# A change to a kernel

A Trainium2 kernel in raw Bass. Each change is traced through the code before it is run; then its result is given, and at the end why.

## The inputs

From the reference program:

~~~python
kernel_name = 'mk_flamingo_gated_d2_seqx_r8_c8ef26'
~~~

The reference program's inputs, by name, type and shape:

~~~text
x: float32 [64, 64, 128]
ctx_2048: float32 [64, 64, 256]
mask_BxS2_if0: int32 [64, 64]
g_xattn: float32 [2]
g_ffn: float32 [2]
L0_xattn_w_qkv: float32 [384, 128]
L0_xattn_w_proj: float32 [128, 128]
L0_xattn_b_proj: float32 [128]
L0_ffn_gate_w: float32 [128, 8]
L0_ffn_sh_gate: float32 [128, 256]
L0_ffn_sh_up: float32 [128, 256]
L0_ffn_sh_down: float32 [256, 128]
L0_ffn_rt_gate: float32 [8, 128, 256]
L0_ffn_rt_up: float32 [8, 128, 256]
L0_ffn_rt_down: float32 [8, 256, 128]
L1_xattn_W_in: float32 [128, 128]
L1_xattn_b_in: float32 [128]
L1_xattn_g_res: float32 [128]
L1_xattn_g_init: float32 [256]
L1_ffn_router_w: float32 [8, 128]
L1_ffn_router_b: float32 [8]
L1_ffn_expert_w: float32 [8, 128, 128]
L1_ffn_expert_b: float32 [8, 128]
~~~

## The kernel

This version passes the check below. Parts that the changes do not touch are left out, as marked.

~~~python
from contextlib import ExitStack
import numpy as np
import concourse.bass as bass
from concourse import mybir
F32 = mybir.dt.float32
F16 = mybir.dt.float16
BF16 = mybir.dt.bfloat16
I32 = mybir.dt.int32
U32 = mybir.dt.uint32
ALU = mybir.AluOpType
ACT = mybir.ActivationFunctionType
AX = mybir.AxisListType
ds = bass.ds
P = 128
# ... lines 15 to 23 left out
        self.par, self.slot = n % 2, n % 4
# ... lines 25 to 56 left out
def flamingo_gated_two_layers(nc, x, ctx_k, ctx_v_swapped, consts, gates, w_qkv, w_proj, b_proj, gate_w,
                              sh_gate_up, sh_down, rt_gate_up, rt_down, patch_mask, w_in, b_in, g_res, g_init,
                              router_w, router_b, expert_w, expert_b, out):
    NT = x.shape[1] // P
    D = P
# ... lines 62 to 64 left out
    E = 8
# ... lines 66 to 77 left out
    with ExitStack() as ctx:
        def sb(name, shape, dt=F32):
            return ctx.enter_context(nc.sbuf_tensor(name, shape, dt))
# ... lines 81 to 89 left out
        identf, upper, ones, decay, exp_no, exp_no8, tile_start, patch_no, place_no, regions, in_group = (
            cst[:, o:o + w] for o, w in zip(CO, CW))
        ident16 = sb("ident16", [P, P], F16)
# ... lines 93 to 95 left out
        tgate = sb("tgate", [P, 4])
# ... lines 97 to 105 left out
        stack = sb("stack", [P, 2, 3, H + 1, 32], F16)
        qc = sb("qc", [P, G, P], F16)
        ktp = sb("ktp", [P, 4, 9 * P], F16)
# ... lines 109 to 111 left out
        negm = sb("negm", [P, 2, HG, G], F16)
        mT = sb("mT", [H, 2, P], F16)
        qbd = arena[:, 0:4 * G * HG * P // 2].bitcast(F16).rearrange("p (s g h t) -> p s g h t", s=4, g=G, h=HG)
# ... lines 115 to 133 left out
        before = sb("before", [P, 1, E], BF16)
# ... lines 135 to 153 left out
        rdn = sb("rdn", [P, E * FF])
        sg = oS
        squares = pexp
        hact = pexp.rearrange("p (c i) t -> p c i t", c=2)
        zeros = sb("zeros", [P, SPARE * DW])
        xs = sb("xs", [P, 4, DW])
        xsT = sb("xsT", [P, 2, P])
        act2T = spare[:, 0:2 * FF].rearrange("p (s f) -> p s f", s=2)
        YS = sb("YS", [P, 4, D])
        ssk = sb("ssk", [P, NT])
        ssv = sb("ssv", [P, 2, NT])
        crms = sb("crms", [P, NT])
        ginit4 = sb("ginit4", [P, CT * D])
        binB4 = sb("binB4", [P, CT * D])
        pm_i = sb("pm_i", [SEQ, SEQ], I32)
        ends16 = sb("ends16", [SEQ, 2, SEQ], BF16)
        pm = sb("pm", [SEQ, 4, SEQ])
        pcmp = ktp[0:SEQ].rearrange("p s x -> p (s x)")[:, 0:SEQ * SEQ].bitcast(BF16).rearrange("p (a b) -> p a b", a=SEQ)
        winT = sb("winT", [P, D])
        gres = sb("gres", [P, 1])
# ... lines 174 to 180 stand in the diff
        two_eps = sb("two_eps", [P, 2])
        minus = sb("minus", [P, 2])
        halves = sb("halves", [P, 2])
        ve2 = sb("ve2", [P, 2])
        xr = sb("xr", [P, 2, D])
        xrT = sb("xrT", [P, 2, P])
        str_ = sb("str_", [P, 2, 6])
        rstdr = sb("rstdr", [P, NT])
        mv2 = sb("mv2", [P, 2, 2])
        xnT4 = sb("xnT4", [P, 4, P])
        hn, hnT = on, onT
        hp = sg
        dp = pexp[:, 0:2, :]
        late_sg = spare[:, 512:512 + 2 * 512].rearrange("p (i t) -> p i t", i=2)
        def shared_act(c, i):
            return pexp[:, 2 * (c % 2) + i, :] if c < EARLY else pexp[:, 2 + i, :]
        def shared_sg(c, i):
            return sg[:, i, :] if c < EARLY else late_sg[:, i, :]
        def gate_bank(c, i):
            return 2 * i if c < EARLY else 4
        def down_bank(c):
            return 4 + c % 2 if c < EARLY else 6
        pick = zeros[:, 0:2 * CT * P].rearrange("p (s t) -> p s t", s=2)
        plug = XNT[:, 0:NT * SEQ]
        DP = CV
        lg1 = sb("lg1", [P, 2, E])
# ... lines 207 to 214 stand in the diff
        sorted_y = nc.dram_tensor("sorted_y", (NS * P, D), F32).ap()
        plugs = nc.dram_tensor("plugs", (NT * PAIRS, SEQ), F32).ap()
        PS = ctx.enter_context(nc.psum_tensor("PS", [P, 8, 512], F32))
        def parts(par, w, col, step, width):
            pitch = (H + 1) * 32
            flat = stack[:, par].rearrange("p w h c -> p (w h c)")[:, w * pitch:]
            if w == 2:
                return flat[:, 0:H * 32].rearrange("p (h c) -> p h c", c=32)[:, :, col:col + width]
            rows = flat[:, col:col + 2 * (pitch + step)].rearrange("p (w x) -> p w x", w=2)
            return rows[:, :, 0:H * 32].rearrange("p w (h c) -> p w h c", c=32)[:, :, :, 0:width]
        def twice_over(src):
            return src.unsqueeze(2).to_broadcast([P, H, 2, HD])
        def own_half(slot):
            return ktp[:, slot].rearrange("p (b x) -> p b x", b=2)[:, :, 0:G * P].rearrange("p b (g t) -> p b g t", g=G)[:, :, :, 0:SEQ]
        def ctx_half(slot):
            skewed = ktp[:, slot, SEQ:SEQ + 2 * 7 * SEQ].rearrange("p (b k t) -> p b k t", b=2, t=SEQ)
            return skewed[:, :, 0:7:2, :]
        def by_seq(bank):
            return bank.rearrange("p (g b t) -> p b g t", g=G, b=2)
        def bank16(b):
            return PS[:, b, :].bitcast(F16)
# ... lines 236 to 248 left out
        S = {n: sem("a_" + n) for n in names.split()}
# ... lines 250 to 256 left out
        late_in = sem("late_in")
        late_ready = sem("late_ready")
        shd_ready = sem("shd_ready")
        bias_ready = sem("bias_ready")
# ... lines 261 to 349 left out
                    sp.wait_ge(S["e_kept"], d.done())
                    sp.dma_start(sorted_y[ds(d.t * P, P)], YS[:, d.slot, :]).then_inc(stored[d.slot], 16)
            walk(sp, NS, 7, load_and_store)
            def store_out(stage):
                o = stage(12)
                if o:
                    sp.wait_ge(S["l_out_ready"], o.done())
                    sp.dma_start(out[:, o.cols(D)], X[:, o.cols(D)]).then_inc(out_done, 16)
            walk(sp, NT, 12, store_out)
            sp.wait_ge(out_done, 16 * NT)
        @block.gpsimd
        def _(pool):
            credit(pool, ("rstd_ready", 1), ("var_eps", 1), ("bias_added", 1), ("v_spread", 1),
                   ("v_half", 1), ("r_copied", 1), ("r_var_eps", 1),
                   ("r_kept", 1))
            quad_credit(pool, ("k_score", 1), ("k_summed", 3))
            credit(pool, *((n, 1) for n in "l_x2 l_vars l_roots l_means l_shifts l_added".split()))
            pool.memset(halfneg[:], -0.5)
            pool.memset(epsc[:], EPS)
            pool.memset(two_eps[:, 0:1], EPS * EPS / (1 + EPS))
# ... lines 370 to 375 stand in the diff
            pool.memset(stack[:, :, 1:3, 0:H, 24:25], 1.0)
# ... lines 377 to 383 stand in the diff
                l, f, a, m, c, k, e, o = (stage(i) for i in (0, 1, 4, 7, 9, 13, 14, 16))
                if m:
                    pool.wait_ge(S["r_moments"], m.done())
                    pool.tensor_tensor(ve2[:, m.par:m.par + 1], mv2[:, m.par, 1:2], epsc[:], ALU.add)\
                        .then_inc(S["r_var_eps"], 1)
                    pool.tensor_copy(mvr[:, ds(m.t, 1)], mv2[:, m.par, 0:1])
                    pool.wait_ge(S["r_var_eps"], m.done())
                    pool.tensor_tensor(rstdr[:, ds(m.t, 1)], ve2[:, m.par:m.par + 1], halfneg[:], ALU.pow)\
                        .then_inc(S["r_copied"], 1)
                if a:
                    arrived(pool, cv_in, a)
                    pool.wait_ge(S["v_kept"], a.done())
                    pool.wait_ge(S["averaged"], a.freed(4, 3))
                    if f:
                        pool.wait_ge(S["bias_added"], f.freed(back=1))
                    for half in range(2):
                        if half:
                            pool.wait_ge(S["v_half"], a.done())
                            if a.t > 12:
                                pool.wait_ge(scattered, 16 * (a.t - 12))
                        rows = slice(64 * half, 64 * half + 64)
# ... lines 405 to 410 left out
                if l:
                    pool.wait_ge(S["moments"], l.done())
                    pool.tensor_tensor(ve[:, l.par:l.par + 1], mv[:, l.par, 1:2], epsc[:], ALU.add)\
# ... lines 414 to 417 left out
                if f:
# ... lines 419 to 422 left out
                    pool.tensor_tensor(xt, xt, bproj[:], ALU.add).then_inc(S["bias_added"], 1)
# ... lines 424 to 426 left out
                if k and k.slot == 3:
                    pool.wait_ge(S["k_faded"], k.quad_done())
                    pool.tensor_scalar(XN2[:, 4 * k.quad:4 * k.quad + 4, D], faded[:], 0.5, 0.5, ALU.mult, ALU.add)\
                        .then_inc(S["k_score"], 1)
                if e and e.slot == 3 and e.t < NT - 1:
                    pool.wait_ge(S["k_ranked"], e.quad_done())
                    pool.tensor_tensor(pairs[:], onehot[:, 0:2, :], onehot[:, 2:4, :], ALU.add).then_inc(S["k_summed"], 1)
                    pool.wait_ge(S["k_summed"], e.quad_done(3, 0))
                    pool.tensor_tensor(four[:], pairs[:, 0:1, :], pairs[:, 1:2, :], ALU.add).then_inc(S["k_summed"], 1)
                    pool.wait_ge(S["k_summed"], e.quad_done(3, 1))
                    pool.tensor_tensor(before[:], before[:], four[:], ALU.add).then_inc(S["k_summed"], 1)
# ... lines 438 to 444 left out
                if l and 2 <= l.n < 12:
                    for dst, src in late_loads[2 * l.n - 4:2 * l.n - 2]:
                        pool.dma_start(dst[:], src).then_inc(late_in, 16)
# ... lines 448 to 455 left out
            for q in range(PAIRS):
                rows = slice(SEQ * q, SEQ * q + SEQ)
                pool.dma_start(plug[rows].rearrange("p (t s) -> p t s", t=NT),
                               plugs.rearrange("(t q) s -> q t s", q=PAIRS)[q:q + 1].to_broadcast([SEQ, NT, SEQ]))\
# ... lines 460 to 465 left out
            pool.tensor_tensor(crms[:], ssk[:], ssv[:, 1, :], ALU.add).then_inc(crms_step, 1)
            pool.wait_ge(crms_step, 1)
            pool.tensor_scalar(crms[:], crms[:], 0.5 / D, EPS, ALU.mult, ALU.add).then_inc(crms_step, 1)
            pool.wait_ge(crms_step, 2)
            pool.tensor_tensor(crms[:], crms[:], halfneg[:].to_broadcast([P, NT]), ALU.pow).then_inc(crms_step, 1)
# ... lines 471 to 479 left out
            def last_step(stage):
                x, v, f, a = (stage(i) for i in (0, 2, 4, 6))
                if x:
# ... lines 483 to 487 left out
                    pool.tensor_tensor(X[:, x.cols(D)], X[:, x.cols(D)], XN2[:, x.t, 0:D], ALU.add)\
                        .then_inc(S["l_x2"], 1)
                if v or a:
                    turn = v.done() if v else a.done() + 4
                    both = slice(0 if v else 1, 2 if a else 1)
# ... lines 493 to 499 left out
                    pool.tensor_tensor(vv[:, par, both], mm[:, par, both, 1], two_eps[:, both], ALU.add)\
                        .then_inc(S["l_vars"], 1)
                    pool.tensor_tensor(nm[:, par, both], mm[:, par, both, 0], minus[:, both], ALU.mult)\
# ... lines 503 to 508 left out
                    pool.tensor_tensor(shifts[:, par, both], nm[:, par, both], roots[:, par, both], ALU.mult)\
                        .then_inc(S["l_shifts"], 1)
                if f:
# ... lines 512 to 514 left out
                    pool.tensor_tensor(X[:, f.cols(D)], X[:, f.cols(D)], DP[:, f.cols(D)], ALU.add)\
# ... lines 516 to 518 left out
        def _(act):
# ... lines 520 to 523 left out
            credit(act, ("h_gated", 2), ("e_turned_kept", 1), ("e_gated", 1), ("e_act_kept", 1), ("c_hp_ready", 1),
                   ("l_hn_ready", 1), ("l_hnT_kept", 1), ("l_normed", 1), ("l_xnT_kept", 1), ("l_mask_kept", 1))
            act.wait_ge(consts_in, 32)
            nc.scalar.activation(tgate[:], gate[:], ACT.Tanh).then_inc(gates_ready, 1)
            def ctx_hi(f):
                arrived(act, ck_in, f)
                act.wait_ge(S["ctx_turned"], f.freed())
                nc.scalar.copy(parts(f.par, 2, 8, 0, 16).rearrange("p h (c d) -> p h c d", c=2),
# ... lines 532 to 537 left out
            def step(stage):
                l, f, s, w, b, n, c, k = (stage(i) for i in (0, 1, 2, 4, 5, 7, 9, 12))
                if n:
                    act.wait_ge(S["projected"], n.freed())
                    act.wait_ge(S["on_turned"], n.done())
                    nc.scalar.copy(onT[:, n.par, :], PS[:, 6, 0:P]).then_inc(S["on_kept"], 1)
                if s:
                    act.wait_ge(S["q_spread"], s.freed(back=1))
                    act.wait_ge(S["qk_turned"], s.done())
                    nc.scalar.copy(qc[:], bank16(5)[:, 0:512].rearrange("p (g t) -> p g t", g=G))\
# ... lines 548 to 550 left out
                if f:
                    act.wait_ge(S["qkv_done"], f.freed())
                    act.wait_ge(S["xnT_done"], f.done())
                    nc.scalar.copy(xnT[:, f.par, :], PS[:, 4, 0:P]).then_inc(S["xnT_kept"], 1)
                if b:
                    exp_chunk(b, 1)
                if s:
                    act.wait_ge(S["ctx_turned"], s.done())
                    last = nc.scalar.copy(ctx_half(s.slot), by_seq(bank16(6)[:, 0:512]))
                    last.then_inc(S["ctx_kept"], 1)
                if w:
# ... lines 562 to 564 left out
                    nc.scalar.copy(mT[:, w.par, :], bank16(6)[0:H, 7 * P:8 * P]).then_inc(S["max_kept"], 1)
                if f:
# ... lines 567 to 570 left out
                    last = nc.scalar.copy(hi, qk.unsqueeze(3).to_broadcast([P, 2, H, 2, HD]))
                    last.then_inc(S["hi_ready"], 1)
                    nc.scalar.copy(XN2[:, ds(f.t, 1), 0:D], PS[:, 4, 3 * P:4 * P].unsqueeze(1)).then_inc(S["v_kept"], 1)
                if b:
                    exp_chunk(b, 2)
                if c:
                    act.wait_ge(S["r_routed"], c.freed())
                    act.wait_ge(S["r_xnT_done"], c.done())
                    nc.scalar.copy(xrT[:, c.par, :], PS[:, 6, 2 * P:3 * P])
                    nc.scalar.copy(XNT[:, c.cols(P)], PS[:, 6, 2 * P:3 * P]).then_inc(S["r_xnT_kept"], 1)
# ... lines 581 to 586 left out
                if b:
                    act.wait_ge(S["o_turned"], b.freed())
                    act.wait_ge(S["averaged"], b.done(4, 3))
                    nc.scalar.copy(oS[:, b.par, :], PS[:, 7, :]).then_inc(S["o_kept"], 1)
                if k and k.slot == 3:
                    act.wait_ge(S["k_choice"], k.quad_done(5, 0))
                    act.wait_ge(S["k_score"], k.quad_freed())
                    nc.scalar.activation(faded[:], top[:], ACT.Tanh, scale=0.5).then_inc(S["k_faded"], 1)
            def shared_gate(c, i):
                act.wait_ge(S["h_lifted"], Tile(c).done(2, i))
                act.wait_ge(S["h_acted"], Tile(c).freed(2, i, back=2))
                nc.scalar.activation(shared_sg(c, i), PS[:, gate_bank(c, i), :], ACT.Silu).then_inc(S["h_gated"], 1)
            def scaled_by_gate(w, k):
                nc.scalar.activation(w, w, ACT.Copy, scale=tgate[:, k:k + 1]).then_inc(late_ready, 1)
            def gates_in_drain(k):
                if k == 5:
                    act.wait_ge(S["o_turned"], Tile(NT - 1).done())
                    shared_gate(0, 0)
                elif k == 6:
                    shared_gate(0, 1)
# ... lines 607 to 613 stand in the diff
                    scaled_by_gate(rdn[:, 512:1024], 2)
                elif k == 9:
                    shared_gate(2, 1)
                    scaled_by_gate(rdn[:, 1024:1536], 2)
                elif k == 10:
                    shared_gate(3, 0)
                    scaled_by_gate(rdn[:, 1536:2048], 2)
                elif k == 11:
                    shared_gate(3, 1)
            walk(act, NT, 12, step, lambda: act.wait_ge(ck_in[2], 16), drain=gates_in_drain)
            act.wait_ge(S["h_acted"], Tile(EARLY - 1).done(2, 1))
            def sorted_step(stage):
                l, f, s, a = stage(0), stage(2), stage(3), stage(4)
                if s:
                    act.wait_ge(S["e_acted"], s.freed())
                    act.wait_ge(S["e_lifted"], s.done())
                    nc.scalar.activation(sg[:, s.par, 0:FF], PS[:, 2 + s.par, 0:FF], ACT.Silu,
                                         scale=xs[:, s.slot, D:DW]).then_inc(S["e_gated"], 1)
                if f:
                    act.wait_ge(S["e_lifted"], f.freed())
                    act.wait_ge(S["e_turned"], f.done())
                    nc.scalar.copy(xsT[:, f.par, :], PS[:, f.par, 0:P]).then_inc(S["e_turned_kept"], 1)
                if a:
                    act.wait_ge(S["e_down"], a.freed())
                    act.wait_ge(S["e_act_turned"], a.done())
                    nc.scalar.copy(act2T[:, a.par, :], PS[:, 4 + a.par, 0:FF]).then_inc(S["e_act_kept"], 1)
# ... lines 640 to 663 left out
            def last_step(stage):
                l, f, n, b, m = (stage(i) for i in (3, 4, 7, 8, 10))
                if l:
                    act.wait_ge(S["l_hnT_done"], l.freed())
                    act.wait_ge(S["l_shifts"], l.done())
                    nc.scalar.activation(hn[:, l.par, :], X[:, l.cols(D)], ACT.Identity,
                                         bias=shifts[:, l.par, 0:1], scale=roots[:, l.par, 0:1]).then_inc(S["l_hn_ready"], 1)
                if n:
                    act.wait_ge(S["l_xnT_done"], n.freed())
                    act.wait_ge(S["l_shifts"], n.done() + 4)
                    nc.scalar.activation(xn[:, n.par, :], X[:, n.cols(D)], ACT.Identity, bias=shifts[:, n.par, 1:2],
                                         scale=roots[:, n.par, 1:2]).then_inc(S["l_normed"], 1)
                if f:
                    act.wait_ge(S["l_mixed"], f.freed())
                    act.wait_ge(S["l_hnT_done"], f.done())
                    nc.scalar.copy(hnT[:, f.par, :], PS[:, 0, 0:P]).then_inc(S["l_hnT_kept"], 1)
                if b:
                    if not (b.turn is None and b.n < 2):
                        act.wait_ge(S["l_masked"], b.freed(back=4))
                    act.wait_ge(S["l_xnT_done"], b.done())
                    nc.scalar.copy(xnT4[:, b.slot, :], PS[:, 2, 0:P]).then_inc(S["l_xnT_kept"], 1)
# ... lines 685 to 691 stand in the diff
            credit(dve, ("stats", 1), ("moments", 1), ("normed", 1), ("lo_ready", 1), ("ctx_stacked", 1),
                   ("q_spread", 1), ("k_kept", 1), ("maxed", 4), ("recip_ready", 1),
                   ("o_normed", 1), ("x_updated", 1), ("r_stats", 1), ("r_moments", 1), ("r_normed", 1))
            quad_credit(dve, ("k_choice", 5), ("k_placed", 2))
            credit(dve, ("h_acted", 2), ("h_added", 1), ("e_acted", 1), ("e_kept", 1),
                   *((n, 1) for n in ("c_dp_kept c_picked c_put l_stats l_moments l_x3 l_stats2 l_moments2 "
                                      "l_masked l_out_ready").split()), ("l_choice", 6))
            dve.sem_inc(sq_summed, 2)
            dve.wait_ge(consts_in, 32)
            dve.tensor_copy(ident16[:], identf).then_inc(weights_ready, 1)
            dve.wait_ge(weights_in, 64)
            dve.tensor_scalar(wqkv[:, 0:D], wqkv[:, 0:D], float(HD) ** -0.5, None, ALU.mult)
            dve.wait_ge(gates_ready, 1)
            dve.tensor_scalar(wproj[:], wproj[:], tgate[:, 0:1], None, ALU.mult).then_inc(weights_ready, 1)
            dve.tensor_scalar(bproj[:], bproj[:], tgate[:, 0:1], None, ALU.mult).then_inc(weights_ready, 1)
            dve.wait_ge(pool_consts, 2)
            dve.wait_ge(mask_in, 16)
            dve.memset(onesf[:], 1.0).then_inc(ends_step, 1)
            dve.tensor_copy(pm[:, 0, :], pm_i[:]).then_inc(ends_step, 1)
            dve.wait_ge(ends_step, 2)
            dve.tensor_tensor_scan(pm[:, 1, :], onesf[0:SEQ, 0:SEQ], pm[:, 0, :], -1.0, ALU.mult, ALU.add)\
                .then_inc(ends_step, 1)
            dve.wait_ge(ends_step, 3)
            dve.tensor_scalar(pm[:, 2, :], pm[:, 1, :], 0.0, float(SEQ), ALU.is_lt, ALU.mult).then_inc(ends_step, 1)
            dve.wait_ge(ends_step, 4)
            dve.tensor_tensor(ends16[:, 0, :], pm[:, 1, :], pm[:, 2, :], ALU.add).then_inc(ends_step, 1)
            dve.tensor_copy(ends16[:, 1, :], place_no[0:SEQ]).then_inc(ends_step, 1)
            no8 = exp_no8.unsqueeze(1).to_broadcast([P, TURN, E])
# ... lines 720 to 722 left out
            def rank_constants():
# ... lines 724 to 726 left out
                dve.tensor_scalar(edges[:], exp_no, float(REGION), float(REGION), ALU.mult, ALU.add)
                dve.tensor_copy(regions16[:], regions).then_inc(rank_consts, 1)
            def choose(g):
# ... lines 730 to 734 left out
                dve.tensor_tensor(isel[:], logits, top[:].unsqueeze(2).to_broadcast([P, TURN, E]), ALU.is_equal)\
                    .then_inc(S["k_choice"], 1)
                dve.wait_ge(S["k_choice"], g.quad_done(5, 1))
                dve.tensor_tensor(numbered[:], isel[:], no8, ALU.mult).then_inc(S["k_choice"], 1)
# ... lines 739 to 741 left out
                dve.tensor_tensor(onehot[:], first8[:].unsqueeze(2).to_broadcast([P, TURN, E]), no8, ALU.is_equal)\
                    .then_inc(S["k_choice"], 1)
            def place(k):
                dve.wait_ge(S["k_ranked"], k.quad_done())
                dve.tensor_tensor(mine[:], ranks, onehot[:], ALU.mult).then_inc(S["k_placed"], 1)
# ... lines 747 to 752 left out
            def step(stage):
# ... lines 754 to 761 left out
                if m:
                    dve.wait_ge(S["bias_added"], m.done())
                    dve.wait_ge(S["projected"], m.done())
                    dve.tensor_tensor(X[:, m.cols(D)], PS[:, 6, P:2 * P], X[:, m.cols(D)], ALU.add)\
# ... lines 766 to 776 left out
                if f:
                    dve.wait_ge(S["ctx_hi"], f.done())
                    dve.tensor_tensor(parts(f.par, 2, 0, 0, 8), CK[:, f.cols(D)].rearrange("p (h d) -> p h d", h=H),
                                      parts(f.par, 2, 8, 0, 8), ALU.subtract).then_inc(S["ctx_stacked"], 1)
# ... lines 781 to 789 left out
                if s:
                    dve.wait_ge(S["q_kept"], s.done())
                    last = dve.tensor_copy(own_half(s.slot), by_seq(bank16(5)[:, 512:1024]))
                    last.then_inc(S["k_kept"], 1)
                if s:
                    for hg in range(HG):
                        last = dve.tensor_scalar(qbd[:, s.slot, :, hg, :], qc[:], in_group[:, hg:hg + 1], None, ALU.mult)
# ... lines 797 to 799 left out
                if c:
# ... lines 801 to 803 left out
                    dve.tensor_scalar(xr[:, c.par, :], X[:, c.cols(D)], mvr[:, ds(c.t, 1)],
                                      rstdr[:, ds(c.t, 1)], ALU.subtract, ALU.mult).then_inc(S["r_normed"], 1)
                if f:
                    dve.wait_ge(S["v_kept"], f.done())
                    dve.tensor_tensor(parts(f.par, 0, 16, -16, 8), PS[:, 4, P:3 * P].rearrange("p (w h d) -> p w h d", w=2, h=H),
                                      parts(f.par, 0, 0, 8, 8), ALU.subtract).then_inc(S["lo_ready"], 1)
                if n:
                    dve.wait_ge(S["o_turned"], n.done())
                    o = PS[:, 5, :].rearrange("p (h w) -> p h w", h=H)
                    dve.reciprocal(rden[:, n.par, :], o[:, :, HD:HD + 1]).then_inc(S["recip_ready"], 1)
                    dve.wait_ge(S["recip_ready"], n.done())
                    dve.tensor_tensor(on[:, n.par, :].rearrange("p (h d) -> p h d", h=H), o[:, :, 0:HD],
                                      rden[:, n.par, :].unsqueeze(2).to_broadcast([P, H, HD]), ALU.mult)\
                        .then_inc(S["o_normed"], 1)
                if a:
                    max_chunk(a, 3)
                if l:
                    dve.wait_ge(S["xnT_done"], l.freed())
                    dve.wait_ge(S["rstd_ready"], l.done())
                    dve.tensor_scalar(xn[:, l.par, :], X[:, l.cols(D)], mv[:, l.par, 0:1],
                                      rstd[:, l.par:l.par + 1], ALU.subtract, ALU.mult).then_inc(S["normed"], 1)
            def shared_product(c, i):
                if i == 0:
                    dve.wait_ge(S["h_down"], Tile(c).freed(back=2 if c < EARLY else 1))
                dve.wait_ge(S["h_gated"], Tile(c).done(2, i))
                dve.tensor_tensor(shared_act(c, i), PS[:, gate_bank(c, i) + 1, :], shared_sg(c, i), ALU.mult)\
                    .then_inc(S["h_acted"], 1)
            def shared_add(c):
                dve.wait_ge(S["h_down"], Tile(c).done())
                xc = X[:, c * CT * D:(c + 1) * CT * D]
# ... lines 834 to 840 stand in the diff
                    shared_product(0, 0)
                elif k == 6:
                    shared_product(0, 1)
                elif k == 7:
                    shared_product(1, 0)
                    shared_product(1, 1)
                    shared_add(0)
                elif k == 8:
                    shared_product(2, 0)
                elif k == 9:
                    shared_product(2, 1)
                    shared_add(1)
                elif k == 10:
                    shared_product(3, 0)
                elif k == 11:
                    shared_product(3, 1)
                    shared_add(2)
            walk(dve, NT, 13, step, lambda: dve.wait_ge(x_in[2], 16), drain=products_in_drain)
            chained = [0]
            def then(ins):
# ... lines 861 to 864 left out
            then(dve.scalar_tensor_tensor(out=cnt[:, 0, :], in0=exp_no, scalar=-float(REGION), in1=counts,
                                          op0=ALU.mult, op1=ALU.add))
            dve.tensor_copy(cnti[:, 0, :], counts).then_inc(tails_known, 1)
            then(dve.tensor_scalar(cnti[:, 1, :], cnt[:, 0, :], float(P - 1), None, ALU.add))
            then(dve.tensor_scalar(cnti[:, 2, :], cnti[:, 1, :], 7, 7, ALU.logical_shift_right, ALU.logical_shift_left))
            then(dve.tensor_copy(cnt[:, 1, :], cnti[:, 2, :]))
            then(dve.tensor_tensor_scan(cnt[:, 2, :], onesf[:, 0:E], cnt[:, 1, :], 0.0, ALU.mult, ALU.add))
            dve.tensor_scalar(cnt[:, 3, :], cnt[:, 1, :], -1.0, float(REGION), ALU.mult, ALU.add)
            then(dve.tensor_tensor(tcmp[:], tile_start.unsqueeze(2).to_broadcast([P, NS, E]),
                                   cnt[:, 2, :].unsqueeze(1).to_broadcast([P, NS, E]), ALU.is_ge))
            then(dve.tensor_tensor(tjump[:], tcmp[:], cnt[:, 3, :].unsqueeze(1).to_broadcast([P, NS, E]), ALU.mult))
            then(dve.tensor_reduce(rowf[:], tjump[:], AX.X, ALU.add))
            dve.tensor_tensor(rows_of[:], rowf[:], tile_start, ALU.add).then_inc(rows_known, 1)
            then(dve.tensor_reduce(texpf[:], tcmp[:, :, 0:E - 1], AX.X, ALU.add))
            digits = texpf[:].rearrange("p (s k) -> p s k", k=4)
            for k in range(1, 4):
                then(dve.scalar_tensor_tensor(out=digits[:, :, 0], in0=digits[:, :, k], scalar=float(E ** k),
                                              in1=digits[:, :, 0], op0=ALU.mult, op1=ALU.add))
# ... lines 883 to 885 left out
            then(dve.tensor_tensor(beyond, posf[:].unsqueeze(2).to_broadcast([P, NT, E - 1]),
                                   edges[:, 0:E - 1].unsqueeze(1).to_broadcast([P, NT, E - 1]), ALU.is_ge))
            then(dve.tensor_tensor(beyond, beyond, cnt[:, 3, 0:E - 1].unsqueeze(1).to_broadcast([P, NT, E - 1]), ALU.mult))
            then(dve.tensor_reduce(back[:], beyond, AX.X, ALU.add))
            dve.tensor_tensor(places[:], posf[:], back[:], ALU.subtract).then_inc(places_known, 1)
            shared_add(EARLY - 1)
            def all_pairs(part):
# ... lines 893 to 895 left out
                dve.tensor_tensor(pcmp[:, lo:hi], ends16[:, 1, lo:hi].unsqueeze(2).to_broadcast([SEQ, SEQ // 4, SEQ]),
                                  ends16[:, 0, :].unsqueeze(1).to_broadcast([SEQ, SEQ // 4, SEQ]), ALU.is_equal)\
                    .then_inc(ends_here, 1)
            def any_of_half(w, seen):
                dve.wait_ge(ends_here, seen)
                into = pcmp[:, :, 0:w] if w > 1 else pm[:, 1, :].unsqueeze(2)
                dve.tensor_tensor(into, pcmp[:, :, 0:w], pcmp[:, :, w:2 * w], ALU.max).then_inc(ends_here, 1)
            def boundaries():
                dve.wait_ge(ends_here, 10)
                dve.tensor_tensor_scan(pm[:, 2, :], onesf[0:SEQ, 0:SEQ], pm[:, 1, :], -1.0, ALU.mult, ALU.add)\
                    .then_inc(plug_step, 1)
                dve.wait_ge(plug_step, 1)
                dve.tensor_scalar(pm[:, 3, :], pm[:, 2, :], 0.0, float(SEQ - 1), ALU.max, ALU.min).then_inc(plug_step, 1)
            def plugs_early(s):
                if s < 4:
                    all_pairs(s)
                elif s == 4:
                    any_of_half(32, 4)
                    any_of_half(16, 5)
                elif s == 5:
                    any_of_half(8, 6)
                    any_of_half(4, 7)
                    any_of_half(2, 8)
                    any_of_half(1, 9)
# ... lines 920 to 930 stand in the diff
                    dve.wait_ge(S["e_down"], d.done())
                    if not (d.turn is None and d.n < 4):
                        dve.wait_ge(stored[d.slot], 16 * d.quad)
                    dve.tensor_copy(YS[:, d.slot, :], PS[:, 6 + d.par, 0:D]).then_inc(S["e_kept"], 1)
                if s:
                    dve.wait_ge(S["e_act_turned"], s.freed())
                    dve.wait_ge(S["e_gated"], s.done())
                    dve.scalar_tensor_tensor(out=hact[:, s.par, 0, 0:FF], in0=PS[:, 2 + s.par, FF:2 * FF],
                                             scalar=xs[:, s.slot, D:DW], in1=sg[:, s.par, 0:FF],
                                             op0=ALU.mult, op1=ALU.mult).then_inc(S["e_acted"], 1)
                if l and l.turn is not None and l.par == 1:
                    half = l.slot // 2
                    dve.wait_ge(squared, 2 * l.turn + half + 1)
                    into = ssk[:, ds(l.turn * CT, CT)] if half == 0 else ssv[:, 0, ds(l.turn * CT, CT)]
                    dve.tensor_reduce(into, squares[:, 2 * half + 1, :].rearrange("p (t d) -> p t d", t=CT), AX.X, ALU.add)\
                        .then_inc(sq_summed, 1)
            walk(dve, NS, 7, sorted_step, early=plugs_early)
            def pick_plugs(c):
                l = Tile(c)
                if c == 0:
# ... lines 951 to 954 left out
                for q in range(PAIRS):
                    rows = slice(SEQ * q, SEQ * q + SEQ)
                    last = dve.tensor_scalar(
                        pick[rows, l.par, :].rearrange("p (t s) -> p t s", t=CT)[:, :, SEQ * q:SEQ * q + SEQ],
                        plug[rows, c * CT * SEQ:(c + 1) * CT * SEQ].rearrange("p (t s) -> p t s", t=CT),
                        patch_no[rows], None, ALU.is_equal)
                last.then_inc(S["c_picked"], 1)
            def depooled(c):
# ... lines 963 to 968 left out
                dve.tensor_tensor(dp[:, f.par, :], PS[:, 7, :], ginit4[:], ALU.mult).then_inc(S["c_dp_kept"], 1)
            def put_down(c):
                dve.wait_ge(S["c_placed"], Tile(c).done())
                dve.tensor_tensor(DP[:, c * CT * D:(c + 1) * CT * D], PS[:, 3, :], binB4[:], ALU.add)\
# ... lines 973 to 984 left out
            def last_step(stage):
# ... lines 986 to 989 left out
                if a:
                    dve.wait_ge(S["l_added"], a.done())
                    dve.wait_ge(S["l_mixed"], a.done())
                    dve.tensor_tensor(X[:, a.cols(D)], PS[:, 1, 0:D], X[:, a.cols(D)], ALU.add).then_inc(S["l_x3"], 1)
# ... lines 994 to 998 left out
                if r:
                    dve.wait_ge(S["l_routed"], r.done())
                    dve.tensor_tensor(lg1[:, r.par, :], PS[:, 3, 0:E], rb1[:], ALU.add).then_inc(S["l_choice"], 1)
# ... lines 1002 to 1011 left out
                    dve.wait_ge(S["l_stats2"], a.done())
                    dve.nop(nofuse=True)
                    dve.bn_aggr(mm[:, a.par, 1, :], str_[:, a.par, :]).then_inc(S["l_moments2"], 1)
                if r:
                    dve.wait_ge(S["l_choice"], r.done(6, 1))
                    dve.nop(nofuse=True)
                    dve.max_index(ix8[:, r.par, :], mx8[:, r.par, :], lg1[:, r.par, :]).then_inc(S["l_choice"], 1)
                if m:
                    dve.wait_ge(S["l_spread"], m.done())
                    dve.wait_ge(S["l_summed"], m.freed())
                    dve.tensor_tensor(z[:, m.par], PS[:, 4:6, :].rearrange("p b (e t) -> p (b e) t", t=P),
                                      xnT4[:, m.slot, :].unsqueeze(1).to_broadcast([P, E, P]), ALU.mult)\
                        .then_inc(S["l_masked"], 1)
                if r:
                    dve.wait_ge(S["l_choice"], r.done(6, 2))
                    dve.tensor_copy(ixf[:, r.par, :], ix8[:, r.par, 0:2]).then_inc(S["l_choice"], 1)
                if o:
                    dve.wait_ge(S["l_summed"], o.done())
                    dve.tensor_tensor(X[:, o.cols(D)], PS[:, 6 + o.par, 0:D], X[:, o.cols(D)], ALU.add)\
                        .then_inc(S["l_out_ready"], 1)
                if r:
# ... lines 1033 to 1043 stand in the diff
        def _(pe):
            credit(pe, ("xnT_done", 1), ("qkv_done", 1), ("qk_turned", 1), ("ctx_turned", 1), ("scored", 4),
                   ("max_turned", 1), ("scored_t", 4), ("averaged", 4), ("o_turned", 1), ("on_turned", 1),
                   ("projected", 1), ("r_xnT_done", 1), ("r_routed", 1))
            quad_credit(pe, ("k_ranked", 1))
            credit(pe, *((n, 1) for n in ("h_down e_turned e_act_turned e_lifted e_down c_depooled c_placed l_hnT_done "
                                          "l_mixed l_xnT_done l_routed l_spread l_mask_turned l_summed").split()),
                   ("h_lifted", 2))
            pe.wait_ge(weights_ready, 3)
            pe.wait_ge(pool_consts, 2)
            def scores_for_max(a, j):
                if j == 0:
                    pe.wait_ge(S["q_spread"], a.done())
                    pe.wait_ge(S["k_kept"], a.done())
                    pe.wait_ge(S["ctx_kept"], a.done())
                pe.wait_ge(S["maxed"], a.freed(4, j, back=2))
                for hg in range(HG):
                    for b in range(2):
                        last = nc.tensor.matmul(PS[64 * b:64 * b + 64, j % 2, hg * P:hg * P + P],
                                                qbd[:, a.slot, j, hg, 64 * b:64 * b + 64], kt[:, a.slot, b, j, :],
                                                start=True, stop=True)
# ... lines 1065 to 1120 left out
            def shared_in_drain(k):
# ... lines 1122 to 1124 left out
                elif k == 6:
                    shared_down(0)
                    shared_lift(1, 1)
                elif k == 7:
                    shared_lift(2, 0)
                    shared_down(1)
                elif k == 8:
                    shared_lift(2, 1)
                elif k == 9:
                    shared_lift(3, 0)
                elif k == 10:
                    shared_down(2)
                    shared_lift(3, 1)
                elif k == 12:
                    shared_down(3)
            def turn_stack(s, w, bank, col, done):
                for g in range(G):
                    last = nc.tensor.transpose(
                        bank16(bank)[:, col + g * P:col + (g + 1) * P],
                        stack[:, s.par, w, g * HG:g * HG + HG, :].rearrange("p h c -> p (h c)"), ident16[:])
                if done:
                    last.then_inc(S[done], 1)
            def step(stage):
# ... lines 1148 to 1183 left out
                if ro and ro.slot == 3:
# ... lines 1185 to 1187 left out
                    nc.tensor.matmul(ranks(0), ones16[:], before[:].to_broadcast([P, TURN, E]), start=False, stop=False)
                    for t in range(TURN - 1):
                        nc.tensor.matmul(ranks(t + 1), ones16[:], onehot[:, t:t + 1, :].to_broadcast([P, TURN - 1 - t, E]),
# ... lines 1191 to 1216 left out
                if c:
                    pe.wait_ge(S["maxed"], c.done(4, 3))
                    nc.tensor.transpose(bank16(6)[0:H, 7 * P:8 * P], negm[:, c.par, :, :].rearrange("p h g -> p (h g)"),
                                        ident16[:]).then_inc(S["max_turned"], 1)
# ... lines 1221 to 1289 left out
                pe.wait_ge(S["c_dp_kept"], f.freed(back=1))
                pe.wait_ge(S["c_hp_ready"], f.done())
                nc.tensor.matmul(PS[:, 7, :], decay, hp[:, f.par, :], start=True, stop=True).then_inc(S["c_depooled"], 1)
            def place_patches(c):
                l = Tile(c)
                pe.wait_ge(S["c_put"], l.freed(back=1))
                pe.wait_ge(S["c_dp_kept"], l.done())
                pe.wait_ge(S["c_picked"], l.done())
                for q in range(CT):
                    at = slice(q * P, q * P + P)
                    last = nc.tensor.matmul(PS[:, 3, at], pick[:, l.par, at], dp[:, l.par, at], start=True, stop=True)
                last.then_inc(S["c_placed"], 1)
            def filling(s):
                if 1 <= s <= NC:
                    place_patches(s - 1)
                if s < NC:
                    depool(s)
                if s % 2 == 0 and 2 <= s <= NC:
                    shared_down(EARLY + s // 2 - 1)
                if s < NC:
                    shared_lift(EARLY + s // 2, s % 2)
# ... lines 1311 to 1317 stand in the diff
                if r:
                    pe.wait_ge(S["l_choice"], r.freed(6, 0, back=6))
                    pe.wait_ge(S["l_xnT_kept"], r.done())
                    nc.tensor.matmul(PS[:, 3, 0:64], xnT4[:, r.slot, :], rw1[:], start=True, stop=True)\
                        .then_inc(S["l_routed"], 1)
                if m:
                    pe.wait_ge(S["l_masked"], m.freed(back=1))
# ... lines 1325 to 1331 stand in the diff
                    pe.wait_ge(S["l_hnT_kept"], f.freed(back=1))
                    if m:
                        pe.wait_ge(S["l_mask_kept"], m.freed(back=1))
                    pe.wait_ge(S["l_hn_ready"], f.done())
                    nc.tensor.transpose(PS[:, 0, 0:P], hn[:, f.par, :], identf).then_inc(S["l_hnT_done"], 1)
                if s:
                    pe.wait_ge(S["l_x3"], s.freed(back=1))
                    pe.wait_ge(S["l_hnT_kept"], s.done())
                    nc.tensor.matmul(PS[:, 1, 0:D], hnT[:, s.par, :], winT[:], start=True, stop=True)\
                        .then_inc(S["l_mixed"], 1)
                if b:
                    pe.wait_ge(S["l_xnT_kept"], b.freed(back=1))
                    pe.wait_ge(S["l_normed"], b.done())
                    nc.tensor.transpose(PS[:, 2, 0:P], xn[:, b.par, :], identf).then_inc(S["l_xnT_done"], 1)
                if y:
                    pe.wait_ge(S["l_out_ready"], y.freed())
                    pe.wait_ge(S["l_masked"], y.done())
                    for e in range(E):
                        nc.tensor.matmul(PS[:, 6 + y.par, 0:D], z[:, y.par, e, :], w1[:, e * D:e * D + D],
# ... lines 1351 to 1361 stand in the diff
    p = np.arange(P)
    same = p[:, None] // 64 == p[None, :] // 64
    ago = p[None, :] - p[:, None]
    keep = np.exp(np.float64(-1e-3))
    fade = -np.expm1(np.float64(-1e-3))
    decay = np.where(same & (ago >= 0), keep * fade ** np.maximum(ago, 0), 0.0)
    rows = (np.arange(8), np.arange(8) - 8, np.arange(ns) * P)
    region = np.zeros((P, 32))
    region[0] = np.tile(np.arange(8) * 33 * P, 4)
    return np.concatenate([np.eye(P), p[:, None] < p[None, :], np.ones((P, P)), decay]
                          + [np.broadcast_to(r, (P, r.size)) for r in rows]
                          + [p[:, None] % 64, np.broadcast_to(np.arange(64), (P, 64)), region, p[:, None] // 32 == np.arange(4)], 1).astype(np.float32)
def kernel(**inputs):
    import numpy as _np
    import concourse.bacc as _bacc
    from concourse import mybir as _mybir
    from concourse.bass_utils import run_bass_kernel_spmd as _run
    i = {k: _np.asarray(v) for k, v in inputs.items()}
    nt, ns = 32, 40
    def pad64(a):
# ... lines 1382 to 1385 left out
    arrays = {
# ... lines 1387 to 1404 left out
        "router_w": pad64(i["L1_ffn_router_w"].T),
        "router_b": _np.broadcast_to(i["L1_ffn_router_b"], (128, 8)),
        "expert_w": i["L1_ffn_expert_w"].transpose(2, 0, 1).reshape(128, -1),
        "expert_b": i["L1_ffn_expert_b"],
# ... lines 1409 to 1416 left out
~~~

## The check

Each version is built for the chip and then run in the instruction-level simulator with its race detector on. The run must end, and the outputs must be finite and agree with the reference within bounds. A version can fail by a data race, a semaphore race, a deadlock, NaN or inf, wrong values, a read of memory that it has not written, or a refusal by the build. The simulator fills memory that was never written with NaN and refuses most reads of bytes that still belong to an earlier tile. The race detector takes semaphore waits and drains, with what follows from them, as order. Queue order serves between TensorE's matmuls and transposes, except in the row-tile case below; on another engine it does not order a compute instruction's write after an earlier compute instruction's read, whatever the distance. It also counts as data races, when nothing orders them, two engines on one PSUM bank and 32-partition quadrant, reads included; two matmuls from different row tiles of one tiling mode into one bank and quadrant; and two Pool instructions in which different Q7 cores both read or both write the same 16 partitions, the cores being counted from each operand's start partition. A wait on an engine's compute instruction covers its earlier compute instructions. Most reads of SBUF or PSUM bytes last written under another tensor's name are refused, padding included.

## Change 1, to the kernel above

~~~diff
--- before.py
+++ after.py
@@ -174,7 +174,8 @@
         rw1 = sb("rw1", [P, 64])
         rb1 = sb("rb1", [P, E])
         w1 = sb("w1", [P, E * D])
-        b1 = sb("b1", [E, D])
+        b1 = sb("b1", [3 * 32, D])
+        b1s = sb("b1s", [3 * 32, D], BF16)
         mvr = sb("mvr", [P, NT])
         mm = sb("mm", [P, 2, 2, 2])
         vv, nm, roots, shifts = (sb(n, [P, 2, 2]) for n in ("vv", "nm", "roots", "shifts"))
@@ -207,8 +208,9 @@
         mx8 = sb("mx8", [P, 2, 8])
         ix8 = sb("ix8", [P, 2, 8], U32)
         ixf = sb("ixf", [P, 2, 2])
-        mask1 = sb("mask1", [P, 2, 2, E], F16)
-        mask1T = sb("mask1T", [E, 2, P])
+        mask0 = sb("mask0", [P, 2, E], F16)
+        mask1 = sb("mask1", [P, 2, 3 * 32], F16)
+        mask1T = sb("mask1T", [3 * 32, 2, P], BF16)
         z = vp.rearrange("p s b h c -> p s (b h c)").rearrange("p s (e t) -> p s e t", e=E)
         ROWS = E * REGION + SPARE * P
         sorted_x = nc.dram_tensor("sorted_x", (ROWS, DW), F32).ap()
@@ -370,6 +372,7 @@
             pool.memset(two_eps[:, 1:2], EPS)
             pool.memset(minus[:], -1.0)
             pool.memset(halves[:], -0.5)
+            pool.memset(b1[:], 0.0)
             pool.memset(stack[:], 0.0)
             pool.memset(vp[:], 1.0).then_inc(pool_consts, 1)
             pool.wait_ge(pool_consts, 1)
@@ -377,7 +380,7 @@
             pool.memset(zeros[:], 0.0).then_inc(pool_consts, 1)
             pool.wait_ge(pool_consts, 2)
             late_loads = ((shd, sh_down), (rdn, rt_down), (w1, expert_w), (winT, w_in), (gres, g_res),
-                          (rw1, router_w), (rb1, router_b), (b1, expert_b),
+                          (rw1, router_w), (rb1, router_b), *((b1[32 * k:32 * k + E], expert_b) for k in range(3)),
                           *((ginit4[:, q * D:q * D + D], g_init) for q in range(CT)),
                           *((binB4[:, q * D:q * D + D], b_in) for q in range(CT)), (rgu, rt_gate_up))
             def step(stage):
@@ -607,7 +610,7 @@
                     shared_gate(1, 0)
                 elif k == 7:
                     shared_gate(1, 1)
-                    act.wait_ge(late_in, 16 * 17)
+                    act.wait_ge(late_in, 16 * 19)
                     scaled_by_gate(rdn[:, 0:512], 2)
                 elif k == 8:
                     shared_gate(2, 0)
@@ -685,7 +688,7 @@
                 if m:
                     act.wait_ge(S["l_summed"], m.freed())
                     act.wait_ge(S["l_mask_turned"], m.done())
-                    nc.scalar.copy(mask1T[:, m.par, :], bank16(0)[0:E, 512:512 + P]).then_inc(S["l_mask_kept"], 1)
+                    nc.scalar.copy(mask1T[:, m.par, :], bank16(0)[0:3 * 32, 512:512 + P]).then_inc(S["l_mask_kept"], 1)
             walk(act, NT, 12, last_step, early=filling)
         @block.vector
         def _(dve):
@@ -834,7 +837,7 @@
                 dve.tensor_tensor(xc, PS[:, down_bank(c), :], xc, ALU.add).then_inc(S["h_added"], 1)
             def products_in_drain(k):
                 if k == 0:
-                    dve.wait_ge(late_in, 16 * 17)
+                    dve.wait_ge(late_in, 16 * 19)
                     dve.tensor_scalar(shd[:], shd[:], tgate[:, 2:3], None, ALU.mult).then_inc(shd_ready, 1)
                 elif k == 5:
                     dve.wait_ge(S["averaged"], Tile(NT - 1).done(4, 3))
@@ -920,11 +923,22 @@
                 elif s == 6:
                     boundaries()
                 elif s == 7:
-                    dve.tensor_scalar(b1[:], b1[:], tgate[0:E, 3:4], None, ALU.mult).then_inc(bias_ready, 1)
+                    dve.tensor_scalar(b1[:], b1[:], tgate[0:3 * 32, 3:4], None, ALU.mult).then_inc(bias_ready, 1)
                     dve.tensor_scalar(gres[:], gres[:], (1 + EPS) ** -0.5, None, ALU.mult).then_inc(bias_ready, 1)
                     dve.wait_ge(bias_ready, 2)
+                    dve.tensor_copy(b1s[:], b1[:]).then_inc(bias_ready, 1)
                     dve.tensor_scalar(winT[:], winT[:], gres[:], tgate[:, 1:2], ALU.mult, ALU.mult)\
                         .then_inc(bias_ready, 1)
+                    mid, low = slice(32, 64), slice(64, 96)
+                    dve.wait_ge(bias_ready, 4)
+                    dve.tensor_tensor(b1[:], b1[:], b1s[:], ALU.subtract).then_inc(bias_ready, 1)
+                    dve.wait_ge(bias_ready, 5)
+                    dve.tensor_copy(b1s[mid], b1[mid]).then_inc(bias_ready, 1)
+                    dve.tensor_copy(b1s[low], b1[low]).then_inc(bias_ready, 1)
+                    dve.wait_ge(bias_ready, 7)
+                    dve.tensor_tensor(b1[low], b1[low], b1s[low], ALU.subtract).then_inc(bias_ready, 1)
+                    dve.wait_ge(bias_ready, 8)
+                    dve.tensor_copy(b1s[low], b1[low]).then_inc(bias_ready, 1)
             def sorted_step(stage):
                 l, s, d = stage(0), stage(3), stage(6)
                 if d:
@@ -1033,11 +1047,13 @@
                     dve.wait_ge(S["l_mask_turned"], r.freed())
                     dve.wait_ge(S["l_spread"], r.freed())
                     dve.wait_ge(S["l_choice"], r.done(6, 3))
-                    dve.tensor_scalar(mask1[:, r.par, 0, :], exp_no, ixf[:, r.par, 0:1], None, ALU.is_equal)\
+                    dve.tensor_scalar(mask0[:, r.par, :], exp_no, ixf[:, r.par, 0:1], None, ALU.is_equal)\
                         .then_inc(S["l_choice"], 1)
                     dve.wait_ge(S["l_choice"], r.done(6, 4))
-                    dve.scalar_tensor_tensor(out=mask1[:, r.par, 1, :], in0=exp_no, scalar=ixf[:, r.par, 1:2],
-                                             in1=mask1[:, r.par, 0, :], op0=ALU.is_equal, op1=ALU.add)\
+                    copies = [P, 3 * 32 // E, E]
+                    dve.scalar_tensor_tensor(out=mask1[:, r.par, :].rearrange("p (c e) -> p c e", e=E),
+                                             in0=exp_no.unsqueeze(1).to_broadcast(copies), scalar=ixf[:, r.par, 1:2],
+                                             in1=mask0[:, r.par, :].unsqueeze(1).to_broadcast(copies), op0=ALU.is_equal, op1=ALU.add)\
                         .then_inc(S["l_choice"], 1)
             walk(dve, NT, 12, last_step, early=filling)
         @block.tensor
@@ -1311,7 +1327,7 @@
                 if s == NC:
                     pe.wait_ge(S["c_put"], Tile(NC - 1).done())
                     pe.wait_ge(S["h_added"], Tile(NC - 1).done())
-            pe.wait_ge(bias_ready, 3)
+            pe.wait_ge(bias_ready, 9)
             pe.wait_ge(late_ready, 8)
             def last_step(stage):
                 f, s, b, r, m, y = (stage(i) for i in (4, 5, 8, 9, 10, 11))
@@ -1325,7 +1341,7 @@
                     pe.wait_ge(S["l_choice"], m.done(6, 5))
                     for e in range(E):
                         last = nc.tensor.matmul(PS[:, 4 + e // 4, e % 4 * P:e % 4 * P + P],
-                                                mask1[:, m.par, 1, e:e + 1].to_broadcast([P, P]), ident16[:],
+                                                mask1[:, m.par, e:e + 1].to_broadcast([P, P]), ident16[:],
                                                 start=True, stop=True)
                     last.then_inc(S["l_spread"], 1)
                 if f:
@@ -1351,11 +1367,11 @@
                                          start=(e == 0), stop=False)
                 if m:
                     pe.wait_ge(*((S["l_hnT_kept"], f.done()) if f else (S["l_mask_kept"], m.freed(back=1))))
-                    nc.tensor.transpose(bank16(0)[0:E, 512:512 + P], mask1[:, m.par, 1, :], ident16[:])\
+                    nc.tensor.transpose(bank16(0)[0:3 * 32, 512:512 + P], mask1[:, m.par, :], ident16[:])\
                         .then_inc(S["l_mask_turned"], 1)
                 if y:
                     pe.wait_ge(S["l_mask_kept"], y.done())
-                    nc.tensor.matmul(PS[:, 6 + y.par, 0:D], mask1T[:, y.par, :], b1[:], start=False, stop=True)\
+                    nc.tensor.matmul(PS[:, 6 + y.par, 0:D], mask1T[:, y.par, :], b1s[:], start=False, stop=True)\
                         .then_inc(S["l_summed"], 1)
             walk(pe, NT, 12, last_step, early=filling)
 def constants(ns):
~~~

### Trace

1. The diff in order.
 - `b1` grows from [8, 128] to [96, 128] F32, and `b1s` [96, 128] BF16 is new.
 - `mask0` [P, 2, 8] F16 is new. `mask1` becomes [P, 2, 96] F16 and `mask1T` becomes [96, 2, P] BF16.
 - Pool gains `memset(b1[:], 0.0)`.
 - `late_loads` has three `expert_b` loads, at partitions 0, 32 and 64.
 - The two `late_in` waits go from 16 * 17 to 16 * 19.
 - The ACT copy of the mask reads 96 PSUM partitions of bank 0.
 - DVE at `s == 7` builds a three-part BF16 split, with `bias_ready` up to 9 and the PE wait at 9.
 - DVE writes `mask0` and then a replicated `mask1`.
 - PE changes its spread index, the transpose width and the operands of the bias matmul.

2. Load count. Seven entries stand before the `b1` ones (shd, rdn, w1, winT, gres, rw1, rb1). With CT = 4, the old list is 7 + 1 + 4 + 4 + 1 = 17 and the new one 7 + 3 + 4 + 4 + 1 = 19. Issue is `late_loads[2 * l.n - 4:2 * l.n - 2]` for 2 <= l.n < 12. Trip n = 2 takes 0:2, n = 6 takes 8:10, n = 10 takes 16:18, and n = 11 takes 18:20, which holds entry 18, `rgu`. All 19 entries fit in the 20 places. Trip n = 11 was an empty slice before. The Pool step has stages up to 16, so its first stage goes through n = 11 like any other tile. The printed waits ask for 304 = 16 * 19, the full sum, so no partial count is used. Lines 448 to 455 are left out.

3. Do the memset and the DMA writes on `b1` race? `pool.memset(b1[:], 0.0)` comes before `pool.memset(vp[:], 1.0).then_inc(pool_consts, 1)`, and `pool.wait_ge(pool_consts, 1)` follows. That wait covers the earlier memset on every Q7 core. The DMAs are issued by Pool much later. They write rows 0-7, 32-39 and 64-71, which are disjoint. The remaining rows hold 0.0, so the 96-partition read finds no unwritten bytes. DVE has passed `dve.wait_ge(pool_consts, 2)` and `dve.wait_ge(late_in, 16 * 19)` before its first use.

4. The DVE chain at `s == 7`, by hand.
 - `b1` scaled: 1. `gres`: 2. Wait 2. `b1s = b1`: 3. `winT`: 4. Wait 4.
 - `b1 -= b1s`: 5. Wait 5.
 - `b1s[mid]`: 6. `b1s[low]`: 7. Wait 7.
 - `b1[low] -= b1s[low]`: 8. Wait 8.
 - `b1s[low]`: 9.
 
 Each dependence has a wait. The subtract overwrites `b1` after the copy that reads it (wait 4). The copies overwrite `b1s` after the subtract that reads it (wait 5). The third part overwrites `b1[low]` after its copy (wait 7), and the last copy follows at wait 8. The semaphore is raised here by one engine only, in order. PE's `pe.wait_ge(bias_ready, 9)` needs the last increment, and the `winT` update lies below it.

5. Are these operands legal? The Trainium skill's VectorE page warns of two SBUF inputs starting in different quadrants. `b1[low]` and `b1s[low]` both start at 64, and the whole-tile subtract has both at 0. The scalar `tgate[0:3 * 32, 3:4]` starts at 0 like `b1[:]`. Partition spans are 96 from 0, 32 from 32 and 32 from 64. The scaled bias needs tgate, which DVE awaited through `gates_ready`.

6. Values of the split. Let v be the scaled bias. After 3, all groups of `b1s` hold hi = bf16(v). After 5, `b1` = v - hi. The mid group becomes bf16(v - hi), and the low group the same for a moment. Then low becomes bf16(v - hi - mid). The rows sum to v at about 24 bits. Rows 8-31 of each group stay 0 through every operation.

7. Mask. `copies` is [128, 12, 8] and `mask1[:, r.par, :]` has 96 = 12 * 8 elements, so column 8c + e holds the choice of expert e. Partition 32k + e after transposing is c = 4k, expert e, which matches the `b1s` row. Other columns meet zero rows. The spread reads `mask1[:, m.par, e:e + 1]`, e = 0..7, the c = 0 copy, with the same values as the old mask.

8. Is `mask0` safe across tiles? Tile 2 rewrites slot 0, last read by the `scalar_tensor_tensor` of tile 0. Before the write stands `dve.wait_ge(S["l_choice"], r.done(6, 3))`, six increments per tile, which lies above all six of tile 0. The read of `mask0` in the same tile is behind `r.done(6, 4)`. `mask1` is written once per tile, after the `l_mask_turned` and `l_spread` waits, so PE has finished with the slot. PE's spread waits `m.done(6, 5)`, the last of the six, and so does the transpose later in the same PE step. All SBUF inputs start at partition 0.

9. PSUM bank 0 is now touched in quadrants 0-2 by the mask transpose, where before it was quadrant 0. Can it meet the hnT traffic? Those accesses cover all quadrants, 0 included. The transpose waits `l_hnT_kept` at `f.done()` or `l_mask_kept` at `m.freed(back=1)`. The next hn transpose waits `l_mask_kept` at `m.freed(back=1)` and `l_hnT_kept` at `f.freed(back=1)`. ACT's copies wait for the PE increments. Completion waits cover every quadrant, so widening adds no pair. Columns are F16 512..639, bytes 1024..1279, inside the 2 KiB bank and clear of bytes 0..511.

10. The transpose output is F16 from F16 with `ident16`, [128, 96] to [96, 128], unit step, even run, 4-byte start. The skill's PSUM page says such a transpose clears the bank's bits and never accumulates; nothing accumulates in bank 0. ACT reads exactly the 96 written partitions and writes BF16 to SBUF, where 0 and 1 are exact.

11. Bias matmul: `mask1T` [96, 128] BF16 and `b1s` [96, 128] BF16 agree in dtype, K = 96 from partition 0, output 128 columns of bank 6 or 7. `start=False` adds to the group opened by e == 0. The accumulation is FP32, so the change from F32 operands within the group does not affect it. PE waits `l_mask_kept` at `y.done()`, and ACT's overwrite of `mask1T` waits `l_summed` at `m.freed()`.

12. Space. `b1` keeps 512 bytes per partition, `b1s` adds 256, `mask0` 32, `mask1` 320, and `mask1T` falls from 1024 to 512. The net growth is 96 bytes. The total cannot be formed from the printed lines.

13. Weighing. No fault was found on the printed lines. The riskiest new access is DVE's read of all 96 rows of `b1`, partly memset and partly loaded. `pool.wait_ge(pool_consts, 1)` closes the write pair, and `dve.wait_ge(late_in, 16 * 19)` closes the read. What is left is a nearly full SBUF or an unseen wait on `late_in` or `bias_ready`. The forecast is a pass.

Verdict before the run: it passes the check (chance of passing: 86 in 100).

### Result

The version passed the check. It also gave the right result on a Trainium2 chip.

## Why change 1 passed

A near version deadlocked:

~~~text
DeadlockException: Deadlock detected!
simulate(): machine quiescent with 6 timeline(s) still parked — deadlock:
  The program has branches, so an instruction said to be still to come may never run.
  Core 0: PE is stuck at I-9450 (EventSemaphore, just before kernel.py:1309): bias_ready (Sem169) is 4 and must be >= 9. Everything found on this core that adds to it has run; DVE I-5024 (TensorScalarPtr, kernel.py:930) is the last in program order.
[cut]
~~~

From that version to this one:

~~~diff
--- before.py
+++ after.py
@@ -930,5 +930,4 @@
                     dve.tensor_scalar(winT[:], winT[:], gres[:], tgate[:, 1:2], ALU.mult, ALU.mult)\
                         .then_inc(bias_ready, 1)
-                elif s == 8:
                     mid, low = slice(32, 64), slice(64, 96)
                     dve.wait_ge(bias_ready, 4)
~~~

The place closest to breaking is the new `pe.wait_ge(bias_ready, 9)`. All nine increments must be issued, and the passing version puts them in one branch, `elif s == 7:`. They come from the `b1` scale, `gres`, the first `b1s` copy, `winT`, the subtract, the mid copy, the low copy, the second low subtract and the last low copy.

The near version has `elif s == 8:` before `mid, low = slice(32, 64), slice(64, 96)`. That moves the last five increments to another call of `plugs_early`. Its message says `bias_ready` is 4 and must be >= 9, that everything found that adds to it has run, and that a DVE TensorScalarPtr is last in program order. It names kernel.py:930, which the diff's header `@@ -930,5 +930,4 @@` makes the `winT` scaling, the fourth increment. So the five were never emitted, and PE waited for ever.

So `walk(dve, NS, 7, sorted_step, early=plugs_early)` never calls `early` with 8, since the moved lines need nothing else to be emitted. The body of `walk` is left out, so which indices it uses is not shown beyond that. The rule is plain counting: a wait needs increments that add up to its value. It comes from the code and the message.

Inside the branch, waits at 2, 4, 5, 7 and 8 order the split. The zeroed and loaded rows of `b1` are covered by the `pool_consts` and `late_in` waits.

The trace in hindsight. Step 4 decided it: its count from 1 to 9 matches PE's wait and is correct on recount. It took for granted that the `s == 7` branch is called at all. Step 13 ranked the 96-row read of `b1` as the riskiest access, while the near run points to where the increments are placed.

The 19 loads, the 20 places and the 96 bytes of net growth hold on recount.

Step 2 rested partly on the left-out `walk_flat`, and step 12 could form no total. The pass settles that SBUF has room and that no unseen wait on `late_in` or `bias_ready` broke. The chip run also gave the right result.

To carry over. When a change adds increments inside a Python branch that a schedule callback selects by index, and raises the wait to match, check that the callback is really called with that index as well as counting the increments.
